# A change to a kernel

A Trainium2 kernel in raw Bass. Each change is traced through the code before it is run; then its result is given, and at the end why.

## The inputs

From the reference program:

~~~python
kernel_name = 'mk_decoder_preln_d2_seqx_r4_845cf4'
~~~

The reference program's inputs, by name, type and shape:

~~~text
x: float32 [8, 112, 512]
ctx_512: float32 [8, 375, 128]
L0_attn_Wq: float32 [512, 2048]
L0_attn_bq: float32 [2048]
L0_attn_Wk: float32 [512, 512]
L0_attn_bk: float32 [512]
L0_attn_Wv: float32 [512, 512]
L0_attn_bv: float32 [512]
L0_attn_Wo: float32 [2048, 512]
L0_attn_bo: float32 [512]
L0_attn_sinks: float32 [32]
L0_xattn_Wq: float32 [2048, 512]
L0_xattn_w_kc_q: float32 [16, 128, 384]
L0_xattn_w_kc_kv: float32 [16, 128, 128]
L0_xattn_W_qr: float32 [16, 384, 64]
L0_xattn_W_kr: float32 [16, 128, 64]
L0_xattn_Wo: float32 [512, 2048]
L0_ffn_w_fc: float32 [2048, 512]
L0_ffn_w_proj: float32 [512, 2048]
L1_attn_Wq: float32 [2048, 512]
L1_attn_Wk: float32 [512, 512]
L1_attn_Wv: float32 [512, 512]
L1_attn_Wo: float32 [512, 2048]
L1_xattn_Wq: float32 [512, 512]
L1_xattn_Wkv_expand: float32 [1024, 128]
L1_xattn_Wout: float32 [512, 512]
L1_ffn_Wg: float32 [2, 512, 8]
L1_ffn_bg: float32 [2, 8]
L1_ffn_Wup: float32 [6, 512, 256]
L1_ffn_bup: float32 [6, 256]
L1_ffn_Wsw: float32 [6, 256, 256]
L1_ffn_bsw: float32 [6, 256]
L1_ffn_Wdn: float32 [6, 256, 512]
L1_ffn_bdn: float32 [6, 512]
L1_ffn_Wsu: float32 [512, 512]
L1_ffn_bsu: float32 [512]
L1_ffn_Wsa: float32 [256, 256]
L1_ffn_bsa: float32 [256]
L1_ffn_Wsd: float32 [512, 512]
L1_ffn_bsd: float32 [512]
~~~

## The kernel

This version passes the check below. Parts that the changes do not touch are left out, as marked.

~~~python
from contextlib import ExitStack
from itertools import islice
import numpy as np
import concourse.bass as bass
from concourse import mybir
F = mybir.dt.float32
R = mybir.dt.float32r
A = mybir.AluOpType
ACT = mybir.ActivationFunctionType
AX = mybir.AxisListType
NB, S, D, L = 8, 112, 512, 375
T = NB * S
P, NT = 128, NB * S // 128
HT = 4 * S
PW = 1024
# ... lines 16 to 33 left out
    for hp in range(9):
# ... lines 35 to 53 left out
def build(nc, g):
# ... lines 55 to 61 left out
    with ExitStack() as ctx:
# ... lines 63 to 81 left out
        XT = at("XT", [128, 2, 4, T], R, rXT)
# ... lines 83 to 89 left out
        PS = ctx.enter_context(nc.psum_tensor("PS", [128, 8, 512], F))
# ... lines 91 to 119 left out
        xn = [at(f"xn{i}", [P, D], F, rSCR + 18432 + i * 2048) for i in range(2)]
# ... lines 121 to 135 left out
        Mhl = [at(f"Mhl{i}", [128, 2, 4, 128], R, rSCR + 8192 + i * 4096) for i in range(2)]
        Krh = [at(f"Krh{i}", [128, 2, 128], R, o) for i, o in enumerate((rSCR + 16384, rSCR + 17408, rHL + 2 * PW * 4))]
        qrh = [at(f"qrh{i}", [128, 2, HT], R, (rSCR + 18432, rHL + 2 * PW * 4 + 1024)[i]) for i in range(2)]
# ... lines 139 to 177 left out
        def C(name, p=128):
            o, n = CONST[name]
            return cst[0:p, o:o + n]
        def M(name, p=128):
# ... lines 182 to 189 left out
        def done(sem, *point, by=1):
            count[sem] = count.get(sem, 0) + by
            assert live[0] or (sem, point) not in value, (sem, point)
            value[sem, point] = count[sem]
            return handle(sem), by
        def landed(sem, *point):
            return done(sem, *point, by=16)
        def upon(sem, *point):
            return handle(sem), value[sem, point] if live[0] else 1
# ... lines 199 to 204 left out
        def psv(bank, p0=0, p1=128):
            return PS[p0:p1, bank, 0:HT].rearrange("p (b s) -> p b s", b=4)
        def pairv(bank, p=S):
# ... lines 208 to 212 left out
        def tr(e, out, in_, n):
            return e.transpose(out, in_, C("ident", n)[:, 0:n])
# ... lines 215 to 220 left out
        def XTt(hl, t):
            return XT[:, hl, :, t * P:(t + 1) * P]
# ... lines 223 to 227 left out
        def load(e, k):
            n = width(k)
            if k >= NSTG:
                e.wait_ge(*(upon("pool_w", k - NSTG) if k - NSTG in cut_no else upon(*freed[k - NSTG])))
                if order[k - NSTG][0] == "kq" and order[k - NSTG][1] % 2 == 0:
                    e.wait_ge(*upon("dve_q", "K", order[k - NSTG][1] // 2))
            e.dma_start(stg[k % NSTG][:, 0:n], g["wst"][where[order[k]], :, 0:n]).then_inc(*landed(f"sp_stg{k % NSTG}", k))
        def round_w(e, k):
# ... lines 236 to 239 left out
            e.activation(slot(k)[:, 0, 0:n], stg[k % NSTG][:, 0:n], ACT.Copy).then_inc(*done("act_w", k))
        def rest_w(e, k):
            n = width(k)
            e.wait_ge(*upon("act_w", k))
            e.tensor_tensor(slot(k)[:, 1, 0:n], stg[k % NSTG][:, 0:n], slot(k)[:, 0, 0:n].bitcast(F),
                            A.subtract).then_inc(*done("pool_w", k))
# ... lines 246 to 248 left out
        def ln_front(e, tag, t, dst, held=None, mv=mv, rs=rs):
            k = t % 2
            e.bn_stats(st6[:, k, 0, :], x[:, t, :]).then_inc(*done("dve_ln", tag, t, "st"))
            e.wait_ge(*upon("dve_ln", tag, t, "st"))
            e.bn_aggr(mv[:, k, :], st6[:, k, 0:1, :].rearrange("p a c -> p (a c)")).then_inc(*done("dve_ln", tag, t, "mv"))
            e.wait_ge(*upon("act_ln", tag, t, "root"))
            e.reciprocal(rs[:, k, 2:3], rs[:, k, 1:2]).then_inc(*done("dve_ln", tag, t, "rstd"))
            if held:
                e.wait_ge(*upon(*held))
            e.wait_ge(*upon("dve_ln", tag, t, "rstd"))
            e.tensor_scalar(dst, x[:, t, :], mv[:, k, 0:1], rs[:, k, 2:3], A.subtract, A.mult).then_inc(*done("dve_ln", tag, t, "xn"))
        def ln_root(e, tag, t):
            e.wait_ge(*upon("dve_ln", tag, t, "mv"))
            e.activation(rs[:, t % 2, 1:2], mv[:, t % 2, 1:2], ACT.Sqrt, bias=eps[:, 0:1], scale=1.0).then_inc(*done("act_ln", tag, t, "root"))
        def ln_turn(e, tag, t, src, bank):
            e.wait_ge(*upon("dve_ln", tag, t, "xn"))
            turn4(e, src, bank).then_inc(*done("pe_ln", tag, t))
        def ln_hi(e, tag, t, bank):
            e.wait_ge(*upon("pe_ln", tag, t))
            e.activation(XTt(0, t), k4(bank), ACT.Copy).then_inc(*done("act_ln", tag, t, "hi"))
        def ln_lo(e, tag, t, bank):
            e.wait_ge(*upon("act_ln", tag, t, "hi"))
            e.tensor_tensor(XTt(1, t), k4(bank), XTt(0, t).bitcast(F), A.subtract).then_inc(*done("dve_ln", tag, t, "lo"))
# ... lines 272 to 274 left out
        def pe_proj0(e):
            def blank(n):
                for i in range(n):
                    last = e.matmul(PS[:, 3, 0:128], xn[1][:, 0:128], xn[1][:, 0:128], start=True, stop=True)
# ... lines 279 to 282 left out
            ln_turn(e, "x", 0, xn[0], 4)
            blank(8).then_inc(*done("pe_p0", "blank"))
            ln_turn(e, "x", 1, xn[1], 5)
            for b, vh in ((0, 0), (1, 0)):
                e.wait_ge(*upon("dve_ln", "x", b, "lo"))
                value0(e, b, vh)
            ln_turn(e, "x", 2, xn[0], 6)
            value0(e, 0, 1)
            value0(e, 1, 1)
            ln_turn(e, "x", 3, xn[1], 7)
            for b in (2, 3):
                e.wait_ge(*upon("dve_ln", "x", b, "lo"))
                value0(e, b, 0)
                value0(e, b, 1)
            for u, (kind, i, half) in enumerate(units0):
# ... lines 298 to 300 left out
                if u == 0 or u == 2:
                    e.wait_ge(*upon("dve_ln", "x", 3 + 3 * half, "lo"))
                for ab in range(2):
                    e.wait_ge(*(upon("dve_p0", u - 4, ab) if u > 3 else upon("dve_v0", (2 * u + ab) % 4)))
                    for kc in range(4):
                        o = kc * 256 + 128 * ab
                        last = mm3(e, PS[:, 2 * u % 8 + ab, 0:HT], w[:, 0, o:o + 128], w[:, 1, o:o + 128],
                                   XT[:, 0, kc, half * HT:(half + 1) * HT], XT[:, 1, kc, half * HT:(half + 1) * HT],
# ... lines 309 to 312 left out
                if u < 2:
                    for t in range(4 + 2 * u, 6 + u):
                        e.wait_ge(*upon("dve_ln", "x", t - 4, "lo"))
                        ln_turn(e, "x", t, xn[t % 2], t)
# ... lines 317 to 320 left out
        def value0(e, b, vh):
            k = piece["v0", vh][b // 4]
            w = has_w(e, k) if b % 4 == 0 else slot(k)
            for kc in range(4):
                o = kc * 256
                last = mm3(e, PS[0:S, b, vh * 256:(vh + 1) * 256], XT[:, 0, kc, b * S:(b + 1) * S],
                           XT[:, 1, kc, b * S:(b + 1) * S], w[:, 0, o:o + 256], w[:, 1, o:o + 256], kc == 0, kc == 3)
# ... lines 328 to 354 left out
        def rope0(e, u):
# ... lines 356 to 358 left out
            c, s_ = b4(C("cos0")), b4(C("sin0"))
            bA, bB = M(name)[:, 2 * n:2 * n + 1], M(name)[:, 2 * n + 1:2 * n + 2]
            a, b = psv(2 * u % 8), psv(2 * u % 8 + 1)
# ... lines 362 to 369 left out
        def dve_proj0(e):
            for i, v in enumerate((1e-5, 1e-6, 1e-11)):
                e.memset(eps[:, i:i + 1], v).then_inc(*done("dve_p0", "eps", i))
            e.memset(xn[1][:, 0:128], 0.0).then_inc(*done("dve_p0", "blank"))
            for t in range(4):
                e.wait_ge(*upon(f"sp_x{t}"))
                ln_front(e, "x", t, xn[t % 2][:, :], (None, ("pe_p0", "blank"), ("pe_ln", "x", 0), ("pe_ln", "x", 1))[t])
# ... lines 377 to 382 left out
            for u in range(2):
                for t in range(4 + 2 * u, 6 + u):
                    e.wait_ge(*upon(f"sp_x{t}"))
                    ln_front(e, "x", t, xn[t % 2][:, :], ("pe_ln", "x", t - 2))
# ... lines 387 to 396 left out
            e.tensor_scalar(M("sinks", S), M("sinks", S), 8.0, None, A.mult).then_inc(*done("dve_p0", "sinks8"))
            e.tensor_copy(ones[:, :], C("ones")[:, 0:S]).then_inc(*done("dve_p0", "ones"))
            e.wait_ge(*upon("dve_p0", "sinks8"))
            e.tensor_copy(skh[:, :], M("sinks", S)).then_inc(*done("dve_p0", "skh"))
            e.wait_ge(*upon("dve_p0", "skh"))
            e.tensor_tensor(skl[:, :], M("sinks", S), skh[:, :].bitcast(F), A.subtract).then_inc(*done("dve_p0", "sinks"))
# ... lines 403 to 406 left out
        def pool_proj0(e):
            def sums(u):
# ... lines 409 to 412 left out
                else:
                    outs = [Kt[:, 2 * i + ab, half * HT:(half + 1) * HT].rearrange("p (b s) -> p b s", b=4) for ab in range(2)]
                e.wait_ge(*upon("dve_p0", u, "b"))
                e.tensor_tensor(outs[0], u0, u1, A.subtract)
# ... lines 417 to 427 left out
            e.wait_ge(*upon("dve_ln", "x", NT - 1, "lo"))
# ... lines 429 to 448 left out
        def pe_att0(e):
            def scores(w):
# ... lines 451 to 459 left out
                for h in range(4):
                    for ab in range(2):
                        for i in range(4):
                            p = slice(32 * i, 32 * i + 32)
# ... lines 464 to 479 left out
            def values(u):
# ... lines 481 to 483 left out
                for i in range(2):
                    last = e.matmul(PS[64 * i:64 * i + 64, 6 + u % 2, 0:HT], V[:, b, (kvh + i) * 64:(kvh + i) * 64 + 64],
# ... lines 486 to 509 left out
        def fill_kz(e, stage, b, src, kz):
            for i in range(4):
                p = slice(32 * i, 32 * i + 32)
                last = e.activation(kz[p, :, i, :], src[p, :, b * S:(b + 1) * S], ACT.Copy)
            last.then_inc(*done(stage, "kz", b))
        def act_att0(e):
            def turned(u):
# ... lines 517 to 519 left out
                e.activation(PT[u % 2][:, :, :].rearrange("p (i j) s -> p i j s", i=2), pairv(4),
                             ACT.Copy).then_inc(*done("act_a0", "pt", u))
# ... lines 522 to 528 left out
            def out(u):
                e.wait_ge(*upon("pe_a0", "pv", u))
                g = 4 * (u % 2)
                e.activation(QO[:, u // 2, g:g + 4, :], psv(6 + u % 2), ACT.Copy).then_inc(*done("act_a0", "o", u))
            e.wait_ge(*upon("pe_ln", "x", NT - 1))
            e.activation(one[:, :], C("ident"), ACT.Copy)
            e.activation(maskR[:, :], C("mask0", S), ACT.Copy).then_inc(*done("act_a0", "mask"))
# ... lines 536 to 595 left out
        def o_hi(e, tag, c, n=16):
# ... lines 597 to 602 left out
            e.activation(XT[:, 0, c % 4, :].rearrange("p (b s) -> p b s", b=NB), o_src(c, n),
                         ACT.Copy).then_inc(*done(f"act_{tag}", "hi", c))
        def o_lo(e, tag, c, n=16):
            hi = XT[:, 0, c % 4, :].rearrange("p (b s) -> p b s", b=NB)
            e.wait_ge(*upon(f"act_{tag}", "hi", c))
            e.tensor_tensor(XT[:, 1, c % 4, :].rearrange("p (b s) -> p b s", b=NB), o_src(c, n), hi.bitcast(F),
                            A.subtract).then_inc(*done(f"dve_{tag}", "lo", c))
        def o_mm(e, c, n, t, w, o):
            return mm3(e, PS[:, t, :], XT[:, 0, c % 4, t * P:(t + 1) * P], XT[:, 1, c % 4, t * P:(t + 1) * P],
                       w[:, 0, o:o + 512], w[:, 1, o:o + 512], c == 0, c == n - 1)
        def pe_out(e, tag, kind, n, ln, rows, held, skip_last=False, lows=None, beside=None):
# ... lines 614 to 624 left out
            for t in range(NT):
                side = beside(t) if beside else ()
                for c in range(n - 4, n):
# ... lines 628 to 633 left out
                    if c < n - 1:
                        for _ in islice(side, 3):
                            pass
                last.then_inc(*done(f"pe_{tag}", "t", t))
                for _ in side:
                    pass
                if t:
                    ln_turn(e, ln, t - 1, rows(t - 1), t - 1)
            for c in (n - 3, n - 1):
                freed[piece[kind, c // 2][0]] = f"pe_{tag}", "t", NT - 1
            if not skip_last:
                ln_turn(e, ln, NT - 1, rows(NT - 1), NT - 1)
# ... lines 646 to 649 left out
        def std_rows(t):
            return xn[t % 2]
        def pe_o0(e):
            def beside(t):
                if t == 3:
                    yield from key_query(e, 0)
                if t == 4:
                    yield from key_query(e, 1, (0,))
                if t == 5:
                    yield from key_query(e, 1, (1,))
                    yield from token_query(e, 0)
            pe_out(e, "o0", "o0", 16, "lnx", std_rows, upon("act_a0", "o", U0 - 2), skip_last=True, beside=beside)
        def act_o0(e):
# ... lines 663 to 666 left out
            key_hi(e, 0)
            for t in range(NT):
                ln_root(e, "lnx", t)
                if t:
                    ln_hi(e, "lnx", t - 1, t - 1)
                if t == 2:
                    key_hi(e, 1)
                if t in (3, 5):
                    key_query_out(e, t // 2 - 1)
                if t == 5:
                    token_query_hi(e, 0)
            ln_hi(e, "lnx", NT - 1, NT - 1)
        def dve_o0(e):
            for c in range(12):
                o_lo(e, "o0", c + 4)
            for t in range(NT):
                residual(e, "o0", t)
                ln_front(e, "lnx", t, xn[t % 2][:, :], ("pe_ln", "lnx", t - 2) if t > 1 else None)
                if t:
                    ln_lo(e, "lnx", t - 1, t - 1)
                if t in (0, 3):
                    key_lo(e, t // 3)
                if t == 5:
                    token_query_lo(e, 0)
            ln_lo(e, "lnx", NT - 1, NT - 1)
# ... lines 692 to 694 left out
        def rotate_columns(e, b):
            tm = ctm[b % 2]
            if b == 0:
                e.wait_ge(*upon("sp_ct", 1))
                e.wait_ge(*upon("sp_ck", 1))
            e.tensor_tensor(tm[0:64, :], kvT[64:128, b, :], tabT[64:128, 1, :], A.mult)
            e.tensor_tensor(tm[64:128, :], kvT[0:64, b, :], tabT[0:64, 1, :], A.mult).then_inc(*done("dve_ctx", "r", b))
            e.wait_ge(*upon("dve_ctx", "r", b))
            e.tensor_tensor(kvT[:, b, :], kvT[:, b, :], tabT[:, 0, :], A.mult).then_inc(*done("dve_ctx", "c", b))
            e.wait_ge(*upon("dve_ctx", "c", b))
            e.tensor_tensor(kvT[:, b, :], kvT[:, b, :], tm[:, :], A.add).then_inc(*done("dve_ctx", "k", b))
# ... lines 706 to 713 left out
        def qx_at(half, h):
            s = 8 * (h // 8) + 4 * half
            return QO[:, s:s + 4, h % 8, :]
        def kbank(half, e_, hp):
            return (5, 6, 7, 1 if hp < 7 else 4)[2 * half + e_]
        def key_query(e, hp, heads=(0, 1)):
            for e_ in heads:
                k = piece["kq", 2 * hp + e_][0]
                w = stg[k % NSTG]
                e.wait_ge(*upon(f"sp_stg{k % NSTG}", k))
                if hp:
                    e.wait_ge(*upon("act_q", "C", hp - 1))
                else:
                    e.wait_ge(*upon("dve_ln", "lnx", 0, "lo"))
                for c in range(3):
                    last = e.matmul(PS[:, 0, e_ * 64:e_ * 64 + 64], w[:, c * 128:c * 128 + 128], w[:, 384 + c * 64:448 + c * 64],
                                    start=c == 0, stop=c == 2)
                    if c == 2:
                        last.then_inc(*done("pe_q", "C", hp, e_))
                    yield
                freed[k] = "pe_q", "C", hp, e_
        def token_query(e, hp):
            k = piece["qx", hp][0]
            w = stg[k % NSTG]
            e.wait_ge(*upon(f"sp_stg{k % NSTG}", k))
            e.wait_ge(*upon("act_q", "C", hp))
            if hp:
                e.wait_ge(*upon("dve_q", "M", hp - 1))
            else:
                e.wait_ge(*upon("dve_ln", "lnx", 2, "lo"))
            for e_ in range(2):
                for kc in range(4):
                    o = e_ * 512 + kc * 128
                    last = e.matmul(PS[:, 2, kc * 128 + e_ * 64:kc * 128 + e_ * 64 + 64], w[:, o:o + 128],
                                    Cf[hp % 2][:, e_ * 64:e_ * 64 + 64], start=True, stop=True)
                    if e_ == 1 and kc == 3:
                        last.then_inc(*done("pe_q", "M", hp))
                    yield
            freed[k] = "pe_q", "M", hp
        def key_query_out(e, hp):
            if hp > 1:
                e.wait_ge(*upon("pe_q", "M", hp - 2))
            e.wait_ge(*upon("pe_q", "C", hp, 1))
            e.activation(Cf[hp % 2][:, :], PS[:, 0, 0:128], ACT.Copy).then_inc(*done("act_q", "C", hp))
        def token_query_hi(e, hp):
            if hp > 1:
                e.wait_ge(*upon("pe_q", "q", hp - 2, 1))
            e.wait_ge(*upon("pe_q", "M", hp))
            e.activation(Mhl[hp % 2][:, 0, :, :], PS[:, 2, :].rearrange("p (k c) -> p k c", k=4),
                         ACT.Copy).then_inc(*done("act_q", "M", hp))
        def token_query_lo(e, hp):
            e.wait_ge(*upon("act_q", "M", hp))
            e.tensor_tensor(Mhl[hp % 2][:, 1, :, :], PS[:, 2, :].rearrange("p (k c) -> p k c", k=4),
                            Mhl[hp % 2][:, 0, :, :].bitcast(F), A.subtract).then_inc(*done("dve_q", "M", hp))
        def key_hi(e, hp):
            if hp > 2:
                e.wait_ge(*upon("pe_q", "k", hp - 3, 1, 1))
            k = piece["kq", 2 * hp][0]
            e.wait_ge(*upon(f"sp_stg{k % NSTG}", k))
            e.activation(Krh[hp % 3][:, 0, :], stg[k % NSTG][:, 576:704], ACT.Copy).then_inc(*done("act_q", "K", hp))
        def key_lo(e, hp):
            k = piece["kq", 2 * hp][0]
# ... lines 776 to 877 stand in the diff
            for b in range(NB):
                rotate_rows(e, b)
            for i in range(2):
                e.tensor_scalar(kxh[i][:, L:L + 1], C("ones")[:, 0:1], 0.0, None, A.mult)
                last = e.tensor_scalar(kxl[i][:, L:L + 1], C("ones")[:, 0:1], 0.0, None, A.mult)
            last.then_inc(*done("pool_x", "pad"))
            keys_parts(e, 0)
            query_parts(e, 0)
        UX = 64
        def keys_parts(e, b):
            e.wait_ge(*upon("dve_ctx", "k", b if b == 0 else NB - 1))
            if b > 1:
                e.wait_ge(*upon("pe_x", "sc", 8 * b - 9))
            e.tensor_copy(kxh[b % 2][:, 0:L], kvT[:, b, :]).then_inc(*done("pool_x", "kh", b))
            e.wait_ge(*upon("pool_x", "kh", b))
            e.tensor_tensor(kxl[b % 2][:, 0:L], kvT[:, b, :], kxh[b % 2][:, 0:L].bitcast(F), A.subtract).then_inc(*done("pool_x", "k", b))
        def pair_of(u):
            return QO[:, 8 * (u // 4 % 2) + u // 8, 2 * (u % 4):2 * (u % 4) + 2, :]
        def query_parts(e, u):
            i = u // 2 % 2
            q = QO[:, 8 * (u // 4 % 2) + u // 8, 4 * i:4 * i + 4, :]
            if u < 8 or u == 32:
                e.wait_ge(*upon("dve_q", "o", u + 1 if u < 8 else 7, u // 32))
                e.wait_ge(*upon("act_q", "o", u + 1 if u < 8 else 7, u // 32))
            if u > 3:
                e.wait_ge(*upon("pe_x", "sc", u - 3))
            e.tensor_copy(qxh[i][:, :, :], q).then_inc(*done("pool_x", "qh", u))
            e.wait_ge(*upon("pool_x", "qh", u))
            e.tensor_tensor(qxl[i][:, :, :], q, qxh[i][:, :, :].bitcast(F), A.subtract).then_inc(*done("pool_x", "q", u))
        def pool_x(e):
            for st in range(UX + 1):
                if st % 2 == 0 and st + 2 < UX:
                    query_parts(e, st + 2)
                if st % 8 == 4 and st // 8 + 1 < NB:
                    keys_parts(e, st // 8 + 1)
                if st:
                    u = st - 1
                    k = u % 4
                    e.wait_ge(*upon("dve_x", "rx", u))
                    e.tensor_tensor(Sx[k][:, :, :], Sx[k][:, :, :], rx[:, k, :].unsqueeze(2).to_broadcast([S, 2, L]),
                                    A.mult).then_inc(*done("pool_x", "p", u))
                if st in (6, 12, 18):
                    rest_w(e, piece["ox", st // 6 - 1][0])
        def x_scores(e, u):
            b, bank = u // 8, 2 * (u % 2)
            if u % 8 == 0:
                e.wait_ge(*upon("pool_x", "k", b))
            e.wait_ge(*upon("pool_x", "q", u // 2 * 2))
            if u > 1:
                e.wait_ge(*upon("act_x", "exp", u - 2))
            for e_ in range(2):
                i, j = u // 2 % 2, 2 * (u % 2) + e_
                last = mm3(e, PS[0:S, bank + e_, 0:L + 1], qxh[i][:, j, :], qxl[i][:, j, :], kxh[b % 2][:, :],
                           kxl[b % 2][:, :], True, True)
            last.then_inc(*done("pe_x", "sc", u))
        def x_largest(e, u):
            bank = 2 * (u % 2)
            e.wait_ge(*upon("pe_x", "sc", u))
            e.tensor_reduce(nm[:, u % 4, :], PS[0:S, bank:bank + 2, 0:L], AX.X, A.max,
                            negate=True).then_inc(*done("dve_x", "nm", u))
        def pe_x(e):
            for st in range(UX + 4):
                if 0 < st < UX:
                    x_scores(e, st)
                if 0 <= st - 3 < UX:
# ... lines 943 to 946 left out
                    else:
                        e.wait_ge(*upon("act_q", "o", 7, 0))
                        e.wait_ge(*upon("act_q", "o", 7, 1))
# ... lines 950 to 953 left out
                if 0 <= st - 4 < UX:
# ... lines 955 to 958 left out
                    else:
                        e.wait_ge(*upon("pool_ctx", "k", NB - 1))
                        e.wait_ge(*upon("dve_q", "o", 7, 1))
# ... lines 962 to 968 left out
                if st == UX + 2:
# ... lines 970 to 972 left out
                    e.matmul(PS[:, 2, 0:16], C("ones"), gam[:, :, 8:16], start=True, stop=True).then_inc(*done("pe_thr"))
        def act_x(e):
            for st in range(UX + 3):
                if 0 <= st - 3 < UX:
# ... lines 977 to 980 left out
                    e.activation(PX[u % 2][:, :, :, :].rearrange("p e c s -> p e (c s)"), PS[0:125, 4:6, 0:3 * S],
                                 ACT.Copy).then_inc(*done("act_x", "px", u))
# ... lines 983 to 1005 left out
        def dve_x(e):
            for st in range(UX + 4):
                if 0 < st < UX:
                    x_largest(e, st)
# ... lines 1010 to 1033 left out
        def ox_part(hl, c, part):
            b0, b1 = ox_batches(c, part)
            return XT[:, hl, c % 4, :].rearrange("p (b s) -> p b s", b=NB)[:, b0:b1, :]
        def ox_hi(e, c, part=1):
# ... lines 1038 to 1040 left out
            elif part == 0:
                e.wait_ge(*upon("act_mag", 15))
            e.activation(ox_part(0, c, part), ox_src(c, part), ACT.Copy).then_inc(*done("act_ox", "hi", c, part))
        def ox_lo(e, c, part=1):
            e.wait_ge(*upon("act_ox", "hi", c, part))
            e.tensor_tensor(ox_part(1, c, part), ox_src(c, part), ox_part(0, c, part).bitcast(F),
                            A.subtract).then_inc(*done("dve_ox", "lo", c, part))
        def value_bank(j):
            return PS[:, j if j < 2 else 7, :]
        def value_of(e, j):
# ... lines 1051 to 1054 left out
            elif j > 2:
# ... lines 1056 to 1059 left out
        def value_hi(e, j):
# ... lines 1061 to 1063 left out
            e.activation(VX[j % 4][:, 0, :], value_bank(j), ACT.Copy).then_inc(*done("act_ox", "v", j))
        def value_lo(e, j):
            e.wait_ge(*upon("act_ox", "v", j))
            e.tensor_tensor(VX[j % 4][:, 1, :], value_bank(j), VX[j % 4][:, 0, :].bitcast(F),
                            A.subtract).then_inc(*done("dve_ox", "v", j))
# ... lines 1069 to 1128 left out
        def quant_lo(e, t):
            e.wait_ge(*upon("act_fq", "hi", t))
            e.tensor_tensor(XTt(1, t), k4(q_bank(t)), XTt(0, t).bitcast(F), A.subtract).then_inc(*done("dve_fq", "lo", t))
# ... lines 1132 to 1135 left out
        def quant_hi(e, t):
            e.wait_ge(*upon("pe_fq", t))
            e.activation(XTt(0, t), k4(q_bank(t)), ACT.Copy).then_inc(*done("act_fq", "hi", t))
# ... lines 1139 to 1145 left out
        def pe_ox(e):
            def product(c, t):
                s = slice(t * P, (t + 1) * P)
                return mm3(e, PS[:, t, :], XT[:, 0, c % 4, s], XT[:, 1, c % 4, s], VX[c % 4][:, 0, :], VX[c % 4][:, 1, :], c == 0,
# ... lines 1150 to 1225 left out
        def pe_ffn(e):
            def turn(t, c4):
# ... lines 1228 to 1231 left out
                elif t == 0:
# ... lines 1233 to 1239 left out
            def product(t, c4):
                e.wait_ge(*upon("dve_f", "lo", t, c4))
                if c4 == 0:
                    e.wait_ge(*(upon("dve_ln", "lnf", t - 1, "lo") if t else upon("act_sign", 1, 6)))
# ... lines 1244 to 1249 left out
            for st in range(NT + 2):
                f, p, r = at_step(st)
                for n in range(4):
                    if f is not None:
# ... lines 1254 to 1257 left out
                        for kc in range(4):
                            for hl in range(2):
                                last = e.matmul(PS[:, n, :], XT[:, hl, kc, f * P:(f + 1) * P], w_rows(ter, 0, 4 * kc + n),
# ... lines 1261 to 1268 left out
                    if r is not None and n == 2:
                        ln_turn(e, "lnf", r, xn[r % 2], 7)
# ... lines 1271 to 1274 left out
        def act_ffn(e):
            def split(t, c4):
# ... lines 1277 to 1279 left out
                e.activation(YT[c4][:, 0, :, :], k4(4 + c4 % 3), ACT.Copy).then_inc(*done("act_f", "hi", t, c4))
            for st in range(NT + 2):
# ... lines 1282 to 1304 left out
                if p is not None:
                    e.wait_ge(*upon("dve_ln", "lnf", p, "mv"))
                    e.activation(rsl[:, p % 2, 1:2], mvl[:, p % 2, 1:2], ACT.Sqrt, bias=eps[:, 0:1], scale=1.0).then_inc(*done("act_ln", "lnf", p, "root"))
        def dve_ffn(e):
            def split(t, c4):
                e.wait_ge(*upon("act_f", "hi", t, c4))
                e.tensor_tensor(YT[c4][:, 1, :, :], k4(4 + c4 % 3), YT[c4][:, 0, :, :].bitcast(F),
                                A.subtract).then_inc(*done("dve_f", "lo", t, c4))
# ... lines 1313 to 1328 left out
            def norm(t):
# ... lines 1330 to 1335 left out
                e.bn_stats(st6[:, k, 0, :], x[:, t, :]).then_inc(*done("dve_ln", "lnf", t, "st"))
                e.wait_ge(*upon("dve_ln", "lnf", t, "st"))
                e.bn_aggr(mvl[:, k, :], st6[:, k, 0:1, :].rearrange("p a c -> p (a c)")).then_inc(*done("dve_ln", "lnf", t, "mv"))
# ... lines 1339 to 1341 left out
                e.reciprocal(rsl[:, k, 2:3], rsl[:, k, 1:2]).then_inc(*done("dve_ln", "lnf", t, "rstd"))
                e.wait_ge(*upon("dve_ln", "lnf", t, "rstd"))
                e.tensor_scalar(xn[k][:, :], x[:, t, :], mvl[:, k, 0:1], rsl[:, k, 2:3], A.subtract, A.mult).then_inc(*done("dve_ln", "lnf", t, "xn"))
# ... lines 1345 to 1376 left out
        ends1 = {u: piece[kind, i][0] for u, (kind, i, e_, h) in enumerate(units1)}
        ends1 = {k: u for u, k in ends1.items()}
        ended1 = {u: k for k, u in ends1.items()}
        def project(e, w, col, half, bank):
            for kc in range(4):
                o = kc * 256 + col
                last = mm3(e, PS[:, bank, 0:HT], w[:, 0, o:o + 128], w[:, 1, o:o + 128],
                           XT[:, 0, kc, half * HT:(half + 1) * HT], XT[:, 1, kc, half * HT:(half + 1) * HT], kc == 0, kc == 3)
            return last
        def unit1(e, u):
# ... lines 1387 to 1390 left out
            if u == 0:
                e.wait_ge(*upon("act_f", "g", NT - 1, 3))
                e.wait_ge(*upon("dve_ln", "lnf", 3, "lo"))
# ... lines 1394 to 1398 left out
        def pe_proj1(e):
            for u in range(2, len(units1)):
                if u == 3:
                    ln_turn(e, "lnf", NT - 1, xn[0], 7)
                if u == 4:
                    e.wait_ge(*upon("dve_ln", "lnf", NT - 1, "lo"))
                unit1(e, u)
            for vh in range(2):
                k = piece["v1", vh][0]
                w = has_w(e, k)
                for b in range(NB):
                    e.wait_ge(*(upon("act_v1", 0, b) if vh else upon("dve_p1", 32 + b)))
                    for kc in range(4):
                        o = kc * 256
                        last = mm3(e, PS[0:S, b, 0:256], XT[:, 0, kc, b * S:(b + 1) * S], XT[:, 1, kc, b * S:(b + 1) * S],
# ... lines 1414 to 1416 left out
        def act_proj1(e):
# ... lines 1418 to 1420 left out
            for vh in range(2):
                for b in range(NB):
                    e.wait_ge(*upon("pe_v1", vh, b))
                    e.activation(V[:, b, vh * 256:(vh + 1) * 256], PS[0:S, b, 0:256], ACT.Copy).then_inc(*done("act_v1", vh, b))
                round_w(e, piece["o1", 1 + vh][0])
        def dve_proj1(e):
            ln_lo(e, "lnf", NT - 1, 7)
            for u in range(len(units1)):
# ... lines 1429 to 1433 left out
                e.tensor_tensor(u0, psv(bank), b4(C("cos1")), A.mult)
                e.tensor_tensor(u1[0:64], psv(bank, 64, 128), b4(C("sin1")[64:128]), A.mult)
                e.tensor_tensor(u1[64:128], psv(bank, 0, 64), b4(C("sin1")[0:64]), A.mult).then_inc(*done("dve_p1", u))
        def pool_proj1(e):
            for u, (kind, i, e_, half) in enumerate(units1):
# ... lines 1439 to 1482 left out
        def turned8(e, tag, u):
# ... lines 1484 to 1486 left out
            e.activation(PT[u % 2][:, :, :].rearrange("p (i j) s -> p i j s", i=2), pairv(4),
                         ACT.Copy).then_inc(*done(f"act_{tag}", "pt", u))
# ... lines 1489 to 1498 left out
        def act_att1(e):
            for st in range(U1 + 4):
# ... lines 1501 to 1506 left out
                if 0 <= st - 4 < U1:
                    u = st - 4
                    e.wait_ge(*upon("pe_a1", "pv", u))
                    e.activation(QO[:, u, :, :].rearrange("p (i j) s -> p i j s", i=2), pairv(6, 128),
                                 ACT.Copy).then_inc(*done("act_a1", "o", u))
# ... lines 1512 to 1537 left out
        def act_o1(e):
            o1 = piece["o1", 0][0]
            for c in range(12):
# ... lines 1541 to 1543 left out
                if c == 6:
                    e.wait_ge(*upon("sp_kc"))
                    e.wait_ge(*upon("pe_a1", "pv", U1 - 1))
                    e.activation(KC[:, 0, :, :], kc_[:, :, :], ACT.Copy).then_inc(*done("act_o1", "kc"))
# ... lines 1548 to 1554 left out
        def dve_o1(e):
            for c in range(12):
                o_lo(e, "o1", c + 4)
                if c == 6:
                    e.wait_ge(*upon("act_o1", "kc"))
                    e.tensor_tensor(KC[:, 1, :, :], kc_[:, :, :], KC[:, 0, :, :].bitcast(F), A.subtract).then_inc(*done("dve_o1", "kc"))
# ... lines 1561 to 1569 left out
        def pe_q2(e):
            units = [(i, e_, half) for half in range(2) for i in range(2) for e_ in range(2)]
            for u, (i, e_, half) in enumerate(units):
                k = piece["q2", i][0]
                if u == 0:
                    e.wait_ge(*upon("dve_ln", "ln2", 3, "lo"))
                if u < 4 and e_ == 0:
                    has_w(e, k)
                if u == 4:
                    ln_turn(e, "ln2", NT - 1, xn[0], NT - 1)
                    e.wait_ge(*upon("dve_ln", "ln2", NT - 1, "lo"))
# ... lines 1581 to 1597 left out
        def act_q2(e):
            for u in range(8):
# ... lines 1600 to 1603 left out
                e.activation(q_at(half, 0, 2 * i + e_), psv(u), ACT.Copy).then_inc(*done("act_q2", u))
            round_w(e, piece["o2", 0][0])
        def dve_q2(e):
            ln_lo(e, "ln2", NT - 1, NT - 1)
            for u in range(8):
                c, half = u // 2, u % 2
                e.wait_ge(*upon("pe_q2", "k", u))
                e.tensor_copy(K2[:, c, half * HT:(half + 1) * HT], PS[:, u, 0:HT]).then_inc(*done("dve_q2", "k", u))
# ... lines 1612 to 1663 left out
        def act_att2(e):
# ... lines 1665 to 1670 left out
            def turned(u):
# ... lines 1672 to 1674 left out
                e.activation(PT[u % 2][:, :, :].rearrange("p (i j) s -> p i j s", i=2), pairv(4),
                             ACT.Copy).then_inc(*done("act_a2", "pt", u))
            def hi(w):
                e.wait_ge(*upon("pe_a2", "pv", w))
                e.activation(parts2(0, w), psv(6 + w % 2), ACT.Copy).then_inc(*done("act_a2", "hi", w))
            e.wait_ge(*upon("pe_ln", "ln2", NT - 1))
            e.activation(maskR[:, :], C("mask1", S), ACT.Copy).then_inc(*done("act_a2", "mask"))
# ... lines 1682 to 1696 left out
        def dve_att2(e):
# ... lines 1698 to 1701 left out
            for w in range(NB + 2):
# ... lines 1703 to 1707 left out
                if w > 1:
                    e.wait_ge(*upon("act_a2", "hi", w - 2))
                    e.tensor_tensor(parts2(1, w - 2), psv(6 + w % 2), parts2(0, w - 2).bitcast(F),
                                    A.subtract).then_inc(*done("dve_a2", "lo", w - 2))
# ... lines 1712 to 1754 left out
        def pe_moe(e):
# ... lines 1756 to 1829 left out
            def turn(t):
                e.wait_ge(*upon("dve_m", "sum", 7, t))
                if t > 1:
                    e.wait_ge(*upon("dve_ln", "lnm", t - 2, "lo"))
# ... lines 1834 to 1836 left out
            for G in range(16):
                up(G, 0)
                if G == 0:
                    e.wait_ge(*upon("dve_ln", "lne", 4, "lo"))
                    ln_turn(e, "lne", NT - 1, RES[:, NT - 1, :], 4)
                    logits(0, 0)
                    e.wait_ge(*upon("dve_ln", "lne", NT - 1, "lo"))
                if G == 8:
                    turn(NT - 1)
                    logits(1, 0)
                    e.wait_ge(*upon("dve_ln", "lnm", NT - 1, "lo"))
# ... lines 1848 to 1865 left out
                if G == 7:
                    e.wait_ge(*upon("dve_ln", "lnm", 3, "lo"))
        def act_moe(e):
            def up(G, h):
                n = EXPERTS[G % 8]
                for ch in range(2):
# ... lines 1872 to 1874 left out
                    e.activation(half_of(Hh[:, 0, ch, :], h), PS[:, 2 * h + ch, 0:HT], ACT.Identity,
                                 bias=M("bup")[:, 2 * n + ch:2 * n + ch + 1], scale=1.0).then_inc(*done("act_m", "h", G, h, ch))
            def sw(G, h):
# ... lines 1878 to 1882 left out
                for ch in range(2):
# ... lines 1884 to 1886 left out
                    e.activation(half_of(Ph[G % 2][:, 0, ch, :], h), PR[h][:, ch, :], ACT.Copy).then_inc(*done("act_m", "p", G, h, ch))
# ... lines 1888 to 1890 left out
            def hi(t):
                e.wait_ge(*upon("pe_ln", "lnm", t))
                e.activation(XTt(0, t), k4(4 + t % 2), ACT.Copy).then_inc(*done("act_ln", "lnm", t, "hi"))
            for G in range(16):
# ... lines 1895 to 1899 left out
                if G % 8 == 2:
                    for j in range(2):
                        n = (4, 3)[j] * P
                        e.wait_ge(*upon("pe_g", "wT", G // 8, j))
                        e.activation(wT[:, j * 512:j * 512 + n], PS[0:24, 6 + j, 0:n], ACT.Copy).then_inc(*done("act_g", "wT", G // 8, j))
                up(G, 1)
                if G == 0:
                    e.wait_ge(*upon("sp_again", 1))
                    e.activation(bias3[:, :], M("bdn", 24), ACT.Copy).then_inc(*done("act_g", "bias"))
                next_w(up_piece(G))
                sw(G, 0)
                if G % 8 == 0:
                    for half in range(2):
                        e.wait_ge(*upon("pe_g", "rows", G // 8, half))
                        e.activation(lg[:, half, :], PS[:, 6 + half, 0:HT], ACT.Copy).then_inc(*done("act_g", "rows", G // 8, half))
                sw(G, 1)
                next_w(sw_piece(G))
                if G % 8 == 1:
                    e.wait_ge(*upon("dve_g", "gw", G // 8))
                    e.activation(gw3[:, :, 0:8], gw[:, :, :], ACT.Copy).then_inc(*done("act_g", "first", G // 8))
                if G % 8:
                    next_w(dn_piece(G - 1))
                if G % 8 == 1:
                    e.wait_ge(*upon("pool_g", "rest", G // 8))
                    e.activation(gw3[:, :, 16:24], gw[:, :, :], ACT.Copy).then_inc(*done("act_g", "again", G // 8))
# ... lines 1925 to 1934 left out
        def dve_moe(e):
            def gate(it, part):
# ... lines 1937 to 1975 left out
                e.tensor_tensor(gw[:, :, :], gt[:, :, :], gs[:, :, 0:1].to_broadcast([P, NT, 8]), A.subtract).then_inc(*done("dve_g", "sub", it))
                e.tensor_tensor(c1[:, :, :, :], gj, gi, A.is_gt).then_inc(*done("dve_g", "gr", it))
                e.tensor_tensor(c2[:, :, :, :], gj, gi, A.is_equal).then_inc(*done("dve_g", "eq", it))
            def up(G, h):
                n = EXPERTS[G % 8]
                for ch in range(2):
                    e.wait_ge(*upon("act_m", "h", G, h, ch))
                    e.scalar_tensor_tensor(out=half_of(Hh[:, 1, ch, :], h), in0=PS[:, 2 * h + ch, 0:HT],
                                           scalar=M("bup")[:, 2 * n + ch:2 * n + ch + 1], in1=half_of(Hh[:, 0, ch, :], h).bitcast(F),
                                           op0=A.add, op1=A.subtract).then_inc(*done("dve_m", "h", G, h, ch))
# ... lines 1986 to 1992 left out
            def rest(G, h):
                for ch in range(2):
                    e.wait_ge(*upon("act_m", "p", G, h, ch))
                    e.tensor_tensor(half_of(Ph[G % 2][:, 1, ch, :], h), PR[h][:, ch, :],
                                    half_of(Ph[G % 2][:, 0, ch, :], h).bitcast(F), A.subtract).then_inc(*done("dve_m", "p", G, h, ch))
# ... lines 1998 to 2013 left out
            def lo(t):
                e.wait_ge(*upon("act_ln", "lnm", t, "hi"))
                e.tensor_tensor(XTt(1, t), k4(4 + t % 2), XTt(0, t).bitcast(F), A.subtract).then_inc(*done("dve_ln", "lnm", t, "lo"))
            def bias():
                e.wait_ge(*upon("act_g", "bias"))
                e.tensor_reduce(third[:, 0:1], C("ident", 24)[:, 16:24], AX.X, A.add).then_inc(*done("dve_g", "third"))
                e.tensor_tensor(brest[:, :], M("bdn", 24), bias3[:, :].bitcast(F), A.subtract).then_inc(*done("dve_g", "brest"))
# ... lines 2021 to 2059 left out
        def pool_moe(e):
# ... lines 2061 to 2063 left out
            for G in range(16):
# ... lines 2065 to 2068 left out
                if G % 8 == 1:
                    e.wait_ge(*upon("act_g", "first", G // 8))
                    e.tensor_tensor(gw3[:, :, 8:16], gw[:, :, :], gw3[:, :, 0:8].bitcast(F), A.subtract).then_inc(*done("pool_g", "rest", G // 8))
                if G % 8:
                    next_w(dn_piece(G - 1))
                if G == 1:
                    for t in range(NT):
                        e.wait_ge(*upon("dve_ln", "lne", t, "xn"))
# ... lines 2077 to 2079 left out
        def sync(e):
# ... lines 2081 to 2083 left out
            def magnitude(q):
                m = "wpj" if q > 7 else "wfc"
                e.wait_ge(*(upon("act_mag", q - 4) if q > 3 else upon("pe_q", "q", 7, 1)))
# ... lines 2087 to 2227 left out
def lay_out(I):
    f = np.float32
    where, _ = stream_plan()
    st = np.zeros((len(where), 128, PW), f)
# ... lines 2232 to 2252 left out
    for h in range(16):
# ... lines 2254 to 2256 left out
        kr = np.concatenate([wkr[e].T, wkr[e + 1].T], 0)
# ... lines 2258 to 2319 left out
~~~

## The check

Each version is built for the chip and then run in the instruction-level simulator with its race detector on. The run must end, and the outputs must be finite and agree with the reference within bounds. A version can fail by a data race, a semaphore race, a deadlock, NaN or inf, wrong values, a read of memory that it has not written, or a refusal by the build. The simulator fills memory that was never written with NaN and refuses most reads of bytes that still belong to an earlier tile. The race detector takes semaphore waits and drains, with what follows from them, as order. Queue order serves between TensorE's matmuls and transposes, except in the row-tile case below; on another engine it does not order a compute instruction's write after an earlier compute instruction's read, whatever the distance. It also counts as data races, when nothing orders them, two engines on one PSUM bank and 32-partition quadrant, reads included; two matmuls from different row tiles of one tiling mode into one bank and quadrant; and two Pool instructions in which different Q7 cores both read or both write the same 16 partitions, the cores being counted from each operand's start partition. A wait on an engine's compute instruction covers its earlier compute instructions. Most reads of SBUF or PSUM bytes last written under another tensor's name are refused, padding included.

## Change 1, to the kernel above

~~~diff
--- before.py
+++ after.py
@@ -776,102 +776,98 @@
             e.wait_ge(*upon("act_q", "K", hp))
             e.tensor_tensor(Krh[hp % 3][:, 1, :], stg[k % NSTG][:, 576:704], Krh[hp % 3][:, 0, :].bitcast(F),
                             A.subtract).then_inc(*done("dve_q", "K", hp))
+        def key_product(e, hp, half):
+            e.wait_ge(*upon("dve_q", "qr", hp, half))
+            if half == 0:
+                e.wait_ge(*upon("dve_q", "K", hp))
+            if hp:
+                e.wait_ge(*upon("dve_q", "o", hp - 1, half))
+                e.wait_ge(*upon("act_q", "o", hp - 1, half))
+            kr, qr = Krh[hp % 3], qrh[half]
+            for j, (a, c) in enumerate(((0, 0), (0, 1), (1, 0))):
+                for e_ in range(2):
+                    r0 = slice(64 * e_, 64 * e_ + 64)
+                    last = e.matmul(PS[:, kbank(half, e_, hp), 0:HT], kr[r0, a, :], qr[r0, c, :], start=j == 0, stop=j == 2)
+                    if j == 2:
+                        last.then_inc(*done("pe_q", "k", hp, half, e_))
         def pe_q(e):
-            def beside(st):
-                if st < 8:
-                    yield from key_query(e, st)
-                if st <= 8:
-                    yield from token_query(e, st - 1)
-            for st in range(2, 10):
-                side = beside(st)
-                hp, i = st - 2, st % 2
-                n_side = 6 * (st < 8) + 8 * (st <= 8)
-                n = n_done = 0
-                e.wait_ge(*upon("dve_q", "M", hp))
-                for half in range(2):
-                    if hp:
-                        e.wait_ge(*upon("dve_q", "qr", hp - 1, half))
-                    elif half:
-                        ln_turn(e, "lnx", NT - 1, xn[0], NT - 1)
-                        e.wait_ge(*upon("dve_ln", "lnx", NT - 1, "lo"))
-                    else:
-                        e.wait_ge(*upon("dve_ln", "lnx", 3, "lo"))
-                    for kc in range(4):
-                        hs = slice(half * HT, (half + 1) * HT)
-                        out = PS[:, 3 + half, 0:HT]
-                        terms = ((0, 0), (0, 1), (1, 0))
-                        for j, (a, c) in enumerate(terms):
-                            last = e.matmul(out, Mhl[i][:, a, kc, :], XT[:, c, kc, hs], start=kc == 0 and j == 0,
-                                            stop=kc == 3 and j == 2)
-                            if kc == 3 and j == 2:
-                                last.then_inc(*done("pe_q", "q", hp, half))
-                            n += 1
-                            while n_done < n_side * n // 24:
-                                next(side)
-                                n_done += 1
+            def token_product(hp, half, side, n_side):
+                n_done = 0
+                if hp:
+                    e.wait_ge(*upon("dve_q", "qr", hp - 1, half))
+                elif half:
+                    ln_turn(e, "lnx", NT - 1, xn[0], NT - 1)
+                    e.wait_ge(*upon("dve_ln", "lnx", NT - 1, "lo"))
+                else:
+                    e.wait_ge(*upon("dve_ln", "lnx", 3, "lo"))
+                hs = slice(half * HT, (half + 1) * HT)
+                for n in range(12):
+                    kc, (a, c) = n // 3, ((0, 0), (0, 1), (1, 0))[n % 3]
+                    last = e.matmul(PS[:, 3 + half, 0:HT], Mhl[hp % 2][:, a, kc, :], XT[:, c, kc, hs], start=n == 0, stop=n == 11)
+                    while n_done < n_side * (n - 1) // 8 and n_done < n_side:
+                        next(side)
+                        n_done += 1
+                last.then_inc(*done("pe_q", "q", hp, half))
                 for _ in side:
                     pass
-                for half in range(2):
-                    e.wait_ge(*upon("dve_q", "qr", hp, half))
-                    if half == 0:
-                        e.wait_ge(*upon("dve_q", "K", hp))
-                    if hp:
-                        e.wait_ge(*upon("dve_q", "o", hp - 1, half))
-                        e.wait_ge(*upon("act_q", "o", hp - 1, half))
-                    kr, qr = Krh[hp % 3], qrh[half]
-                    for j, (a, c) in enumerate(((0, 0), (0, 1), (1, 0))):
-                        for e_ in range(2):
-                            r0 = slice(64 * e_, 64 * e_ + 64)
-                            last = e.matmul(PS[:, kbank(half, e_, hp), 0:HT], kr[r0, a, :], qr[r0, c, :], start=j == 0, stop=j == 2)
-                            if j == 2:
-                                last.then_inc(*done("pe_q", "k", hp, half, e_))
-                    if hp == 7 and half == 0:
-                        e.wait_ge(*upon("act_q", "C", 7))
-                        x_scores(e, 0)
+            for hp in range(8):
+                e.wait_ge(*upon("dve_q", "M", hp))
+                token_product(hp, 0, token_query(e, hp + 1) if hp < 7 else iter(()), 8 * (hp < 7))
+                if hp:
+                    key_product(e, hp - 1, 1)
+                token_product(hp, 1, key_query(e, hp + 2) if hp < 6 else iter(()), 6 * (hp < 6))
+                key_product(e, hp, 0)
+            e.wait_ge(*upon("act_q", "C", 7))
+            x_scores(e, 0)
+            key_product(e, 7, 1)
         def act_q(e):
-            for st in range(2, 10):
-                if st < 8:
-                    key_hi(e, st)
-                    key_query_out(e, st)
-                if st == 9:
+            def parts(hp, half):
+                if hp:
+                    e.wait_ge(*upon("pe_q", "k", hp - 1, half, 1))
+                e.wait_ge(*upon("pe_q", "q", hp, half))
+                e.activation(qrh[half][:, 0, :], PS[:, 3 + half, 0:HT], ACT.Copy).then_inc(*done("act_q", "qr", hp, half))
+            def out(hp, half):
+                e.wait_ge(*upon("pe_q", "k", hp, half, 1))
+                e.activation(qx_at(half, 2 * hp + 1), psv(kbank(half, 1, hp)), ACT.Copy).then_inc(*done("act_q", "o", hp, half))
+            for hp in range(8):
+                if hp < 6:
+                    key_hi(e, hp + 2)
+                if hp < 7:
+                    token_query_hi(e, hp + 1)
+                else:
                     e.activation(expo[:, :], C("ones")[:, 0:1], ACT.Exp)
-                if st > 1:
-                    hp = st - 2
-                    for half in range(2):
-                        if hp:
-                            e.wait_ge(*upon("pe_q", "k", hp - 1, half, 1))
-                        e.wait_ge(*upon("pe_q", "q", hp, half))
-                        e.activation(qrh[half][:, 0, :], PS[:, 3 + half, 0:HT], ACT.Copy).then_inc(*done("act_q", "qr", hp, half))
-                if st <= 8:
-                    token_query_hi(e, st - 1)
-                if st > 1:
-                    hp = st - 2
-                    for half in range(2):
-                        h = 2 * hp + 1
-                        e.wait_ge(*upon("pe_q", "k", hp, half, 1))
-                        e.activation(qx_at(half, h), psv(kbank(half, 1, hp)), ACT.Copy).then_inc(*done("act_q", "o", hp, half))
+                parts(hp, 0)
+                if hp:
+                    out(hp - 1, 1)
+                if hp < 6:
+                    key_query_out(e, hp + 2)
+                parts(hp, 1)
+                out(hp, 0)
+            out(7, 1)
         def dve_q(e):
-            for st in range(2, 10):
-                if st < 8:
-                    key_lo(e, st)
-                if st > 1:
-                    hp = st - 2
-                    for half in range(2):
-                        e.wait_ge(*upon("act_q", "qr", hp, half))
-                        e.tensor_tensor(qrh[half][:, 1, :], PS[:, 3 + half, 0:HT], qrh[half][:, 0, :].bitcast(F),
-                                        A.subtract).then_inc(*done("dve_q", "qr", hp, half))
-                if st <= 8:
-                    token_query_lo(e, st - 1)
-                if st > 1:
-                    hp = st - 2
-                    for half in range(2):
-                        if hp == 7 and half:
-                            x_largest(e, 0)
-                        h = 2 * hp
-                        e.wait_ge(*upon("pe_q", "k", hp, half, 0))
-                        e.tensor_copy(qx_at(half, h), psv(kbank(half, 0, hp))).then_inc(*done("dve_q", "o", hp, half))
-                for b in range(NB)[st - 2 + (st > 4):st - 1 + (st > 3)]:
-                    rotate_columns(e, b)
+            def parts(hp, half):
+                e.wait_ge(*upon("act_q", "qr", hp, half))
+                e.tensor_tensor(qrh[half][:, 1, :], PS[:, 3 + half, 0:HT], qrh[half][:, 0, :].bitcast(F),
+                                A.subtract).then_inc(*done("dve_q", "qr", hp, half))
+            def out(hp, half):
+                e.wait_ge(*upon("pe_q", "k", hp, half, 0))
+                e.tensor_copy(qx_at(half, 2 * hp), psv(kbank(half, 0, hp))).then_inc(*done("dve_q", "o", hp, half))
+            for hp in range(8):
+                if hp < 6:
+                    key_lo(e, hp + 2)
+                if hp < 7:
+                    token_query_lo(e, hp + 1)
+                parts(hp, 0)
+                if hp:
+                    out(hp - 1, 1)
+                if hp < 7:
+                    rotate_columns(e, hp)
+                parts(hp, 1)
+                if hp == 6:
+                    rotate_columns(e, 7)
+                out(hp, 0)
+            x_largest(e, 0)
+            out(7, 1)
         def pool_q(e):
             e.wait_ge(*upon("sp_ct", 1))
             e.wait_ge(*upon("sp_ck", 1))
~~~

### Trace

1. The diff, hunk by hunk.
- `key_product(hp, half)` becomes a helper: it writes banks 5, 6 (half 0) or 7 and 1 (half 1; 7 and 4 for hp 7), reads `Krh[hp % 3]` and `qrh[half]`, and increments `pe_q`.
- `pe_q`: `token_product` writes bank 3+half. Side work is now `token_query(hp+1)` (bank 2) in half 0 and `key_query(hp+2)` (bank 0) in half 1. `key_product(hp-1, 1)` moves into the next trip. `x_scores(0)` (banks 0, 1) stands before `key_product(7, 1)`.
- `act_q`: order per trip is key_hi, token_query_hi, parts(hp,0), out(hp-1,1), key_query_out, parts(hp,1), out(hp,0), with out(7,1) at the end.
- `dve_q`: the same interleave, with `rotate_columns` inside and `x_largest(0)` before out(7,1).

2. Side counts. The generators yield 8 (2 × 4) and 6 (2 × 3) times. With n_side 8, `n_side * (n - 1) // 8` is -1 at n=0, 0 at n=1, 1 at n=2 and 8 at n=9. With 6 it is 6 at n=9. So `next(side)` is called exactly 8 or 6 times, and no StopIteration escapes. The final drain runs the `freed[k]` line. `last` is the n=11 matmul. For hp 7, n_side is 0 and `iter(())` is never asked. These counts hold.

3. Trip 0: can it hang? PE waits M 0, which `act_o0` and `dve_o0` supply at t == 5. Side token_query(1) waits `act_q C 1`, also from t == 5. Then `ln_turn(e, "lnx", NT - 1, ...)` is issued, and ACT and DVE finish `ln_hi`/`ln_lo` for t=7 before entering their q stage. key_query(2) waits C 1, then ACT `key_query_out(e, 2)` follows `parts(0, 0)`. All suppliers precede.

4. Middle trip, hp=3. ACT `key_hi(5)` waits k(2,1,1). PE issues `key_product(2, 1)` after token_product(3,0), which needs M 3 (ACT trip 2), qr(2,0) (trip 2) and C 4 (trip 2) for token_query(4). The key product needs qr(2,1) and o(1,1), both from trip 2. ACT parts(3,0) needs k(2,0,1) and q(3,0), both issued. ACT key_query_out(5) waits C(5,1), issued beside token_product(3,1), which needs qr(2,1). Nothing waits on something later in its own chain. Staging order and depth (`NSTG`, the stream plan) are in lines left out, so the loads cannot be checked fully there.

5. Buffers. Does `Mhl[(hp+1) % 2]` get overwritten early? token_query_hi(hp+1) waits `"pe_q", "q", hp - 1, 1`, the last reader. `qrh[half]` is rewritten after `"pe_q", "k", hp - 1, half, 1`, which covers the six matmuls that read it. `Krh[(hp+2) % 3]` was last used by product hp-1, and key_hi waits for k(hp-1,1,1). `Cf[hp % 2]` waits for M hp-2. Banks 3 and 4 are rewritten after qr(hp-1, half), whose DVE read follows the ACT read. Bank 2 waits dve M of the previous hp, and bank 0 waits act C of the previous hp.

6. Key banks. Banks 5, 6, 7 and 1 are reused only after both `"dve_q", "o", hp - 1, half` and `"act_q", "o", hp - 1, half`. Bank 4 in product (7,1) follows the wait on qr(7,1), the last reader of token_product(7,1). These lines close every reuse by `key_product` itself.

7. `x_scores(0)`: bank is 0, so it writes PS[0:112, 0, 0:376] and PS[0:112, 1, 0:376]. Bank 0 was last read by key_query_out(7), and `e.wait_ge(*upon("act_q", "C", 7))` covers that. Who last read bank 1? `kbank(1, 1, 6)` takes index 3 with hp < 7, giving 1. So key_product(6,1) wrote it, and ACT `out(6, 1)` reads `psv(1)` over 128 partitions.

8. Is out(6,1) ordered before that write? ACT trip 7 is: expo, parts(7,0), out(6,1), parts(7,1), out(7,0), then out(7,1). PE's waits from trip 7 up to x_scores are:
- M 7 and qr(6,0), DVE, earlier than out(6,1) on ACT;
- for key_product(6,1): qr(6,1), o(5,1);
- for token_product(7,1): qr(6,1);
- for key_product(7,0): qr(7,0), K 7, dve o(6,0), act o(6,0);
- C 7, from ACT trip 5.

The latest ACT instruction any of these implies is parts(7,0), through DVE qr(7,0). out(6,1) comes right after it.

9. Do the waits within x_scores close it? `upon("pool_x", "k", 0)` follows dve_ctx k 0, from DVE trip 0. `upon("pool_x", "q", 0)` follows o(1,0) of both engines. The `act_x exp` wait is only for u > 1. None of the printed waits reaches out(6,1). `rotate_rows`, earlier on Pool, is in left-out lines and its waits are not seen; its printed uses concern context rows. The wait that does cover it, `"act_q", "o", hp - 1, half` with hp 7 and half 1, stands in `key_product(e, 7, 1)`, issued after x_scores.

10. How was it ordered before? In the removed ACT loop, both outs of hp 6 preceded qr(7,0) in stage 9, so PE's wait on qr(7,0) covered them. Moving out(6,1) behind parts(7,0) removed that cover. In time, ACT very likely finishes the read during token_product(7,1), so values would probably be right. Yet no semaphore orders the TensorE write after the ScalarE read. The Trainium skill's PSUM page also asks for semaphores by bank and quadrant, and the engines here share bank 1 in all four quadrants.

11. Remaining places. x_largest(0) waits sc 0, which PE issues before key_product(7,1), so DVE is not stuck. rotate_columns runs 0..6 and then 7 at hp 6, each once. keys_parts(0) needs only batch 0. The slices of key and token products are unchanged, so operand legality does not move.

12. Weighing: no hang, shape or value fault was found on printed lines. The one fault is bank 1: `x_scores(e, 0)` overwrites it with no wait covering ACT `out(6, 1)`. A detector that counts only waits and drains, with what follows from them, as order between engines should report it on any schedule. The forecast is a data race, with the unseen `rotate_rows` waits as the small remaining doubt.

Verdict before the run: it fails with a data race (chance of passing: 8 in 100).

### Result

The version failed with a data race.

~~~text
PsumBankConflict: PSUM bank conflict (core 0): PE WRITE(PS) and the earlier Activation READ(PS) both use PSUM bank 1, partitions 0-31, and nothing orders them: the earlier instruction is Activation instruction #219 and engine PE is only synchronized with Activation instructions through #218.
Prior Instruction I-11327 : ACT Activation wait:S[pe_q]>=67 out=[dt.float32@QO_51_set+11312:[[15232, 128], [896, 4], [1, 112]]] in=[dt.float32@PS_set+512:[[4096, 128], [1, 448]], 0, 1, 0] func=ActivationFunctionType.Copy  update:S[act_q]++1
Current Instruction I-3589 :  PE Matmult out=[dt.float32@PS_set+512:[[4096, 112], [1, 376]]] in=[dt.float32r@kxh0_128_set:[[376, 128], [1, 376]], dt.float32r@qxh0_124_set+112:[[448, 128], [1, 112]]] start_tensor_calc=True stop_tensor_calc=False tile_size=(128, 128) tile_position=(0, 0) 
~~~

## Trying a fix

Steps 7 to 9 found this fault. Activation instruction #219, waiting for `pe_q` 67, is `out(6, 1)` reading bank 1; #218 is `parts(7, 0)`. Matmult I-3589 belongs to `x_scores(e, 0)`, which therefore has to wait for `"act_q", "o", 6, 1` itself.

~~~diff
--- before.py
+++ after.py
@@ -819,4 +819,5 @@
                 key_product(e, hp, 0)
             e.wait_ge(*upon("act_q", "C", 7))
+            e.wait_ge(*upon("act_q", "o", 6, 1))
             x_scores(e, 0)
             key_product(e, 7, 1)
~~~

The wait puts the last bank 1 read before the score matmuls. It cannot hang: `out(6, 1)` needs only `key_product(6, 1)`, issued earlier, and ACT work whose suppliers also come earlier. Bank 0 keeps its wait, and bank 4 is covered by `qr(7, 1)`. What remains is a fault that this one hid in later stages or in buffers placed by left-out lines, which is a modest risk. Chance of passing: 88 in 100.

The patched version passed the check.

The pass confirms that the added order closes the only fault the check found; the patched version was not run on a chip. The patch cures the fault and keeps the whole change. It gives up only the freedom of `x_scores(e, 0)` to start before `out(6, 1)` has ended, an order that `key_product(e, 7, 1)` asked for anyway.

## Why change 1 failed

The deciding rule, in the check's text and in the Trainium skill's PSUM page, is that two engines on one bank and quadrant must be ordered. Before the change both outs of hp 6 preceded stage 9's first `qr` on ACT, so PE's wait on `qr` of (7, 0) covered them. On a chip an overlap would raise `PSUM_COLLISION` and could spoil the read. With twelve matmuls of `token_product(7, 1)` in between, it looks unlikely.

The trace in hindsight. The forecast was right, and steps 7 to 9 decided it. Step 6 is false in "These lines close every reuse by `key_product` itself": `if hp:` skips both waits for hp 0. There the `lnx` banks 5, 6 and 1 are closed by `upon("dve_ln", "lnx", NT - 1, "lo")` in `token_product(0, 1)`, which precedes both products of hp 0. Bank 7 is no `lnx` bank, since `NT` is 896 // 128 = 7; its last earlier reader in the printed code, `out(u)` of `act_att0`, stands earlier on ACT than the `hi` behind that same wait. Step 3 is false in "for t=7" for the same reason: the last `lnx` tile, `NT - 1`, is t=6; its conclusion stands. Step 2 is false in "`iter(())` is never asked": the final `for _ in side` asks it and gets nothing, which does no harm. Step 4 left the staging order open, and the patched version ran to its end without a hang. Step 9 left the unseen `rotate_rows` waits open, and the failing run settles them: PE was not ordered after `out(6, 1)`.

To carry over. When a bank's reader is moved later on its engine, check every next writer of that bank, including one outside the reworked loop such as the early `x_scores(e, 0)`, for a wait that still reaches that reader.
